# A change to a kernel

A Trainium2 kernel in Tile for eight cores. Each change is traced through the code before it is run; then its result is given, and at the end why.

## The inputs

From the reference program:

~~~python
kernel_name = 'mk_adj_preln_d1_adj_1024_ce7db2'
_drawn_inputs = setup_float32
def setup_float32(seed: int = 0):
    np.random.seed(seed)
    _w = jnp.asarray
    def _rec_inputs():
        import jax
        import jax.numpy as jnp
        _gk = jax.random.key(0)
        x = -0.0003929 + 0.9999 * jax.random.normal(jax.random.fold_in(_gk, 1), (32, 512, 1024), jnp.float32)
        _w = (1.0 + jnp.arange(512, dtype=jnp.float32)) ** -0.5
        _w = _w / _w.mean()
        _pij = jnp.clip(0.0078125 * _w[:, None] * _w[None, :], 0.0, 1.0)
        _a = jax.random.uniform(jax.random.fold_in(_gk, 2), (512, 512)) < _pij
        _a = jnp.logical_or(_a, jnp.swapaxes(_a, -1, -2))
        _a = jnp.logical_or(_a, jnp.eye(512, dtype=bool))
        _af = _a.astype(jnp.float32)
        _af = _af * jax.random.uniform(jax.random.fold_in(_gk, 3), (512, 512), jnp.float32, 0.05, 0.198159)
        adj = _af
        return x, adj
    x, adj = _rec_inputs()
    def _L0_gnn_setup():
        import jax, jax.numpy as jnp
        import numpy as np
        NEG_SLOPE = 0.01
        key = jax.random.key(0)
        k1, k2, k3, k4, k5 = jax.random.split(key, 5)
        B, C, N, O = (32, 512, 1024, 512)
        x = jax.random.normal(k1, (B, C, N), dtype=jnp.float32)
        wq = jax.random.normal(k2, (C,), dtype=jnp.float32) * (1.0 / np.sqrt(C))
        wk = jax.random.normal(k3, (C,), dtype=jnp.float32) * (1.0 / np.sqrt(C))
        wm = jax.random.normal(k4, (O, C), dtype=jnp.float32) * (1.0 / np.sqrt(C))
        bm = jax.random.normal(k5, (O,), dtype=jnp.float32) * 0.01
        return {'x': x, 'wq': wq, 'wk': wk, 'wm': wm, 'bm': bm}
    _L0_gnn_all = _L0_gnn_setup()
    _L0_gnn_in = {k: v for k, v in _L0_gnn_all.items() if k in ('wq', 'wk', 'bm', )}
    del _L0_gnn_all
    return {
        "x": x,
        "adj": adj,
        "L0_gnn_wq": _L0_gnn_in["wq"],
        "L0_gnn_wk": _L0_gnn_in["wk"],
        "L0_gnn_bm": _L0_gnn_in["bm"],
    }
def setup_float32(seed=0):
    import zlib
    import numpy as np
    out = dict(_drawn_inputs(seed))
    spreads = {}
    factors = {'L0_gnn_wq': 8.0, 'L0_gnn_wk': 8.0, 'L0_gnn_bm': 6.631}
    for name, (base, spread) in spreads.items():
        noise = np.random.default_rng([zlib.crc32(name.encode()), seed]).standard_normal(out[name].shape)
        drawn = base * np.exp(spread * noise) if base else spread * noise
        out[name] = jnp.asarray(drawn.astype(out[name].dtype))
    for name, factor in factors.items():
        out[name] = (out[name] * factor).astype(out[name].dtype)
    return out
def setup_inputs():
    return {k: jnp.asarray(v).astype(jnp.bfloat16) for k, v in setup_float32(0).items()}
~~~

## The kernel

This version passes the check below.

~~~python
from concourse import mybir, bass
from concourse.libnrt import CoreAddress, logical_to_physical_core_id, get_dma_mask_from_physical
from concourse.masks import make_identity
BF, F32 = mybir.dt.bfloat16, mybir.dt.float32
ALU = mybir.AluOpType
ACT = mybir.ActivationFunctionType
AX = mybir.AxisListType
ENG = mybir.EngineType
NB, CT, NT, OT, N = 4, 4, 8, 4, 1024
NSLOT = 3
SLOPE = 0.01
def input_shard_spec():
    return {"x": (("core_a", "core_b", "hbm"), None, None)}
def route(arm, r):
    me = arm.logical % 8
    phys = logical_to_physical_core_id(arm.logical - me + r, arm.node_id_4)
    at = CoreAddress.from_physical(phys)
    mask = get_dma_mask_from_physical(arm.pa.phys, phys)
    return dict(pid=at.pnc, routing_id=at.rid, dma_engine_mask=mask)
def lanes(arm, r):
    return bin(route(arm, r)["dma_engine_mask"]).count("1")
def kernel(tc, ins, outs):
    nc = tc.nc
    x, out = ins["x"], outs[0]
    with (
        tc.sbuf_pool(name="const", bufs=1) as cp,
        tc.sbuf_pool(name="data", bufs=2) as dp,
        tc.sbuf_pool(name="small", bufs=4) as sp,
        tc.psum_pool(name="pz", bufs=2) as pz,
        tc.psum_pool(name="py", bufs=2) as py,
        tc.psum_pool(name="pm", bufs=1) as pm,
    ):
        land = [[cp.tile([128, N], BF, name=f"land{s}_{t}") for t in range(NSLOT)] for s in range(7)]
        flat = [t[:] for s in land for t in s]
        with tc.collective(replica_groups=[list(range(8))], shared_outs=flat, sems=8 * NSLOT) as cc:
            with tc.manual_schedule(engines={ENG.PE, ENG.DVE, ENG.Activation, ENG.Pool}):
                body(tc, nc, ins, out, x, cp, dp, sp, pz, py, pm, land, flat, cc)
def body(tc, nc, ins, out, x, cp, dp, sp, pz, py, pm, land, flat, cc):
    V, S, P = nc.vector, nc.scalar, nc.tensor
    xs = [cp.tile([128, CT, N], BF, name=f"x{b}") for b in range(NB)]
    adj = cp.tile([128, OT, 512], BF, name="adj")
    rows = cp.tile([12, 128], BF, name="rows")
    def load0(c):
        nc.sync.dma_start(out=xs[0][:, c], in_=x[0, c * 128:(c + 1) * 128, :])
    def load_adj(h):
        nc.sync.dma_start(out=adj[:, 2 * h:2 * h + 2], in_=ins["adj"][h * 256:(h + 1) * 256, :].rearrange("(t p) c -> p t c", p=128))
    load0(0)
    for i, k in enumerate(("L0_gnn_wq", "L0_gnn_wk", "L0_gnn_bm")):
        nc.sync.dma_start(out=rows[i * 4:(i + 1) * 4, :], in_=ins[k][:].rearrange("(t p) -> t p", p=128))
    load0(1)
    load_adj(0)
    load0(2)
    load0(3)
    load_adj(1)
    for b in range(1, NB):
        nc.sync.dma_start(out=xs[b][:], in_=x[b].rearrange("(t p) n -> p t n", p=128))
    identf = cp.tile([128, 128], F32, name="identf")
    make_identity(nc, identf[:])
    ident = cp.tile([128, 128], BF, name="ident")
    ones = cp.tile([128, 128], BF, name="ones")
    mhalf = cp.tile([128, CT], F32, name="mhalf")
    warm = cp.tile([128, 1], F32, name="warm")
    V.memset(mhalf[:], -0.5)
    S.activation(warm[:], mhalf[:, 0:1], ACT.Exp)
    V.memset(ones[:], 1.0)
    H, Y, E, ST = {}, {}, {}, {}
    def stats(b, c):
        if b not in ST:
            ST[b] = {k: sp.tile([128, CT] + w, F32, name=k, bufs=2) for k, w in (("mv", [2]), ("ve", []), ("nm", []), ("rs", []), ("nmr", []))}
        st = sp.tile([128, 2, 6], F32, name="bnst")
        for i in range(2):
            V.bn_stats(out=st[:, i], in_=xs[b][:, c, i * 512:(i + 1) * 512])
        V.bn_aggr(out=ST[b]["mv"][:, c], in_=st[:])
    def hid_dve(b, c):
        if b not in H:
            H[b] = dp.tile([128, CT, N], BF, name="h")
        V.tensor_scalar(H[b][:, c], xs[b][:, c], ST[b]["rs"][:, c:c + 1], ST[b]["nmr"][:, c:c + 1], ALU.mult, ALU.add)
        V.tensor_scalar(H[b][:, c], H[b][:, c], 0.0, None, ALU.max)
    def rsq(b, c0, c1, fast=False):
        t, s, G = ST[b], slice(c0, c1), nc.gpsimd
        W = V if fast else G
        W.tensor_scalar(t["ve"][:, s], t["mv"][:, s, 1], 1e-5, None, ALU.add)
        W.tensor_scalar(t["nm"][:, s], t["mv"][:, s, 0], -1.0, None, ALU.mult)
        G.tensor_tensor(t["rs"][:, s], t["ve"][:, s], mhalf[:, s], ALU.pow)
        G.tensor_tensor(t["nmr"][:, s], t["nm"][:, s], t["rs"][:, s], ALU.mult)
    def hid(b, c):
        if b not in H:
            H[b] = dp.tile([128, CT, N], BF, name="h")
        S.activation(H[b][:, c], xs[b][:, c], ACT.Relu, bias=ST[b]["nmr"][:, c:c + 1], scale=ST[b]["rs"][:, c:c + 1])
    def qk(b):
        E[b] = {}
        ps = pm.tile([128, NT, 2], F32, name="misc")
        for n in range(NT):
            for c in range(CT):
                P.matmul(ps[:, n], H[b][:, c, n * 128:(n + 1) * 128], wqk[:, c], start=c == 0, stop=c == CT - 1)
        qk_fin(b, ps)
    def qk_fin(b, ps):
        t = sp.tile([128, NT, 2], F32, name="qksb", bufs=2)
        V.tensor_copy(out=t[:], in_=ps[:])
        m = sp.tile([128, 1], F32, name="qmp", bufs=2)
        V.tensor_reduce(out=m[:], in_=t[:, :, 0], axis=AX.X, op=ALU.max)
        E[b].update(qk=t, m=m)
    def qmax_pe(b):
        ps = pm.tile([128, 128], F32, name="misc")
        P.transpose(ps[:], E[b]["m"][:].to_broadcast([128, 128]), identf[:])
        E[b]["T"] = ps
    def qmax(b):
        e, t = E[b], E[b]["qk"]
        g = sp.tile([128, 1], F32, name="qmg", bufs=2)
        V.tensor_reduce(out=g[:], in_=e["T"][:], axis=AX.X, op=ALU.max)
        tm = sp.tile([128, NT], F32, name="tm", bufs=2)
        V.tensor_scalar(tm[:], t[:, :, 1], g[:], 0.0, ALU.add, ALU.max)
        nq = sp.tile([128, 2], F32, name="nq", bufs=2)
        V.tensor_scalar(nq[:, 0:1], g[:], -1.0, None, ALU.mult)
        V.tensor_scalar(nq[:, 1:2], g[:], -SLOPE, None, ALU.mult)
        d = sp.tile([128, NT], BF, name="dcol", bufs=2)
        S.activation(d[:], tm[:], ACT.Exp, scale=SLOPE - 1.0)
        e.update(nq=nq, d=d)
    def qexp(b):
        e, t = E[b], E[b]["qk"]
        a = sp.tile([128, NT], F32, name="acol", bufs=2)
        S.activation(a[:], t[:, :, 0], ACT.Exp, bias=e["nq"][:, 0:1])
        cc_ = sp.tile([128, NT], F32, name="ccol", bufs=2)
        S.activation(cc_[:], t[:, :, 0], ACT.Exp, bias=e["nq"][:, 1:2], scale=SLOPE)
        e.update(a=a, c=cc_)
    def bcast(b, col, name, fast=False):
        e = E[b]
        e[name] = dp.tile([128, N], BF, name=name)
        ps = pm.tile([128, NT, 128], BF, name="bc")
        for n in range(NT):
            P.transpose(ps[:, n], e[col][:, n:n + 1].to_broadcast([128, 128]), ident[:])
        if fast:
            V.tensor_copy(out=e[name][:], in_=ps[:].rearrange("p t m -> p (t m)"))
        else:
            S.copy(out=e[name][:], in_=ps[:].rearrange("p t m -> p (t m)"))
    def soft(b, n):
        e = E[b]
        e[n] = dp.tile([128, N], BF, name=f"e{n}")
        V.tensor_scalar(e[n][:], e["D"][:], e["c"][:, n:n + 1], e["a"][:, n:n + 1], ALU.mult, ALU.max)
    def psum_e(b, k):
        e = E[b]
        if k < 4:
            e["s", k] = dp.tile([128, N], BF, name=f"s{k}", bufs=1)
            V.tensor_tensor(e["s", k][:], e[2 * k][:], e[2 * k + 1][:], ALU.add)
        else:
            i, j = {4: (0, 1), 5: (2, 3), 6: (0, 2)}[k]
            V.tensor_tensor(e["s", i][:], e["s", i][:], e["s", j][:], ALU.add)
    def den(b, terms):
        ps = pm.tile([128, NT], F32, name="misc")
        for j in range(NT):
            for i, t in enumerate(terms):
                P.matmul(ps[:, j:j + 1], t[:, j * 128:(j + 1) * 128], ones[:, 0:1], start=i == 0, stop=i == len(terms) - 1)
        rf = sp.tile([128, NT], F32, name="rcolf", bufs=2)
        V.reciprocal(rf[:], ps[:])
        r = sp.tile([128, NT], BF, name="rcol", bufs=2)
        V.tensor_copy(out=r[:], in_=rf[:])
        E[b]["r"] = r
    def ypair(b, half, p, part=None):
        if p == 0 and part in (None, 0):
            Y[b, half] = dp.tile([128, NT, 256], BF, name=f"y{half}")
        if part in (None, 0):
            Y["ps"] = py.tile([128, 2, 256], F32, name="ypsum")
        ps = Y["ps"]
        for i in range(2) if part is None else [part]:
            n = 2 * p + i
            for c in range(CT):
                P.matmul(ps[:, i], H[b][:, c, n * 128:(n + 1) * 128], wT[:, c, half * 256:(half + 1) * 256],
                         start=c == 0, stop=c == CT - 1)
        if part in (None, 1):
            S.copy(out=Y[b, half][:, 2 * p:2 * p + 2], in_=ps[:])
    def main(b, o, hooks={}):
        z = pz.tile([128, N], F32, name="z")
        y = Y[b, o // 2]
        for n in range(NT):
            for f in hooks.get(n, ()):
                f()
            for i in range(2):
                s = slice(i * 512, (i + 1) * 512)
                P.matmul(z[:, s], y[:, n, (o % 2) * 128:(o % 2 + 1) * 128], E[b][n][:, s], start=n == 0, stop=n == NT - 1)
        return z
    def fin1(b, o, z):
        t = dp.tile([128, N], BF, name="t", bufs=4)
        V.tensor_tensor(t[:], z[:], E[b]["R"][:], ALU.mult)
        S.activation(t[:], t[:], ACT.Relu, bias=bm[:, o:o + 1])
        return t
    def fin3(b, o, t):
        V.tensor_tensor(t[:], t[:], xs[b][:, o], ALU.add)
    def ship(b, o, t):
        k = b * OT + o
        slot = k % NSLOT
        for arm in tc.SwitchCoreId([ENG.Pool, ENG.SP], n=128):
            me = arm.logical % 8
            if me:
                if k >= NSLOT:
                    cc.wait_inc(cc.sems[7 * NSLOT + slot], lanes_from0(arm, me), acquire_for_writing=[], block_collective=True)
                cc.remote_dma(land[me - 1][slot][:], t[:], remote_sem=cc.sems[(me - 1) * NSLOT + slot], **route(arm, 0))
                continue
            if k == 0:
                cc.wait_entry_barrier(synchronizes=flat)
            nc.sync.dma_start(out=out[b, o * 128:(o + 1) * 128, :], in_=t[:])
            for s in range(1, 8):
                buf = land[s - 1][slot]
                cc.wait_inc(cc.sems[(s - 1) * NSLOT + slot], lanes(arm, s), acquire=[buf[:]])
                nc.sync.dma_start(out=out[s * NB + b, o * 128:(o + 1) * 128, :], in_=buf[:])
            if k + NSLOT < NB * OT:
                for s in range(1, 8):
                    cc.remote_sem_update(cc.sems[7 * NSLOT + slot], release=[land[s - 1][slot][:]], **route(arm, s))
    def lanes_from0(arm, me):
        return lanes(arm, 0)
    wT = cp.tile([128, CT, 512], BF, name="wT")
    wqk = cp.tile([128, CT, 2], BF, name="wqk")
    bm = cp.tile([128, OT], F32, name="bm")
    def wtrans(h):
        ps = py.tile([128, CT, 256], BF, name="ypsum")
        for c in range(CT):
            for t in range(2):
                P.transpose(ps[:, c, t * 128:(t + 1) * 128], adj[:, 2 * h + t, c * 128:(c + 1) * 128], ident[:])
        S.copy(out=wT[:, :, h * 256:(h + 1) * 256], in_=ps[:])
    stats(0, 0)
    rsq(0, 0, 1)
    V.tensor_copy(out=ident[:], in_=identf[:])
    stats(0, 1)
    rsq(0, 1, 2)
    wtrans(0)
    ps = pm.tile([128, 12], BF, name="misc")
    P.transpose(ps[:], rows[:], ident[:12, :12])
    hid(0, 0)
    stats(0, 2)
    rsq(0, 2, 3)
    hid(0, 1)
    stats(0, 3)
    rsq(0, 3, 4, True)
    V.tensor_copy(out=wqk[:], in_=ps[:, 0:8].rearrange("p (j c) -> p c j", j=2))
    V.tensor_copy(out=bm[:], in_=ps[:, 8:12])
    hid(0, 2)
    hid_dve(0, 3)
    E[0] = {}
    psq = pm.tile([128, NT, 2], F32, name="misc")
    za = [pz.tile([128, 4, 256], F32, name="z") for _ in range(2)]
    def ya_c(c):
        for n in range(NT):
            P.matmul(za[n // 4][:, n % 4], H[0][:, c, n * 128:(n + 1) * 128], wT[:, c, 0:256], start=c == 0 and n % 2 == 0, stop=c == CT - 1 and n % 2 == 1)
    def qk_c(c):
        for n in range(NT):
            P.matmul(psq[:, n], H[0][:, c, n * 128:(n + 1) * 128], wqk[:, c], start=c == 0 and n == 0, stop=c == CT - 1 and n == NT - 1)
    ya_c(0)
    qk_c(0)
    ya_c(1)
    qk_c(1)
    qk_c(2)
    ya_c(2)
    qk_c(3)
    stats(1, 0)
    stats(1, 1)
    rsq(1, 0, 2)
    qk_fin(0, psq)
    wtrans(1)
    qmax_pe(0)
    ya_c(3)
    qmax(0)
    qexp(0)
    Y[0, 0] = dp.tile([128, NT, 256], BF, name="y0")
    ypair(0, 1, 0)
    for i in range(2):
        S.copy(out=Y[0, 0][:, 4 * i:4 * i + 2], in_=za[i][:, 0:2])
    bcast(0, "d", "D", True)
    for i in range(2):
        S.copy(out=Y[0, 0][:, 4 * i + 2:4 * i + 4], in_=za[i][:, 2:4])
    for n in range(NT):
        soft(0, n)
    ypair(0, 1, 1)
    ypair(0, 1, 2)
    ypair(0, 1, 3)
    hid(1, 0)
    hid(1, 1)
    stats(1, 2)
    stats(1, 3)
    rsq(1, 2, 4)
    for b in range(NB):
        nx, n2 = b + 1 < NB, b + 2 < NB
        if b == 0:
            z = main(b, 0, {6: [lambda: den(0, [E[0][n] for n in range(NT)])]})
            hid(1, 2)
            z1 = main(b, 1, {2: [lambda: bcast(0, "r", "R")]})
            stats(2, 0)
            stats(2, 1)
            t = fin1(b, 0, z)
            hid(1, 3)
            stats(2, 2)
            rsq(2, 0, 3)
            fin3(b, 0, t)
            ship(b, 0, t)
            stats(2, 3)
            rsq(2, 3, 4)
            t = fin1(b, 1, z1)
            z = main(b, 2, {2: [lambda: qk(1)], 5: [lambda: qmax_pe(1)]})
            qmax(1)
            qexp(1)
            fin3(b, 1, t)
            ship(b, 1, t)
            ypair(1, 0, 0)
            bcast(1, "d", "D")
            t = fin1(b, 2, z)
            ypair(1, 0, 1)
            soft(1, 0)
            soft(1, 1)
            fin3(b, 2, t)
            ship(b, 2, t)
            for n in range(2, 8):
                soft(1, n)
            z = main(b, 3)
            hid(2, 0)
            hid(2, 1)
            psum_e(1, 0)
            t = fin1(b, 3, z)
            ypair(1, 0, 2)
            hid(2, 2)
            ypair(1, 0, 3)
            hid(2, 3)
            fin3(b, 3, t)
            ship(b, 3, t)
            for k in range(1, 7):
                psum_e(1, k)
            continue
        if b == 1:
            ypair(b, 1, 0)
            ypair(b, 1, 1)
        den(b, [E[b]["s", 0]])
        hooks = {4: [lambda: bcast(b, "r", "R")]}
        if nx:
            hooks[2] = [lambda: qk(b + 1)]
            hooks[6] = [lambda: qmax_pe(b + 1), lambda: qmax(b + 1), lambda: qexp(b + 1)]
        z = main(b, 0, hooks)
        t = fin1(b, 0, z)
        if b > 1:
            ypair(b, 1, 0)
            ypair(b, 1, 1)
        if n2:
            stats(b + 2, 0)
            stats(b + 2, 1)
        fin3(b, 0, t)
        ship(b, 0, t)
        if n2:
            stats(b + 2, 2)
            stats(b + 2, 3)
            rsq(b + 2, 0, 4)
        z = main(b, 1, {3: [lambda: bcast(b + 1, "d", "D")]} if nx else {})
        if nx:
            soft(b + 1, 0)
            soft(b + 1, 1)
        t = fin1(b, 1, z)
        ypair(b, 1, 2)
        if nx:
            soft(b + 1, 2)
            soft(b + 1, 3)
        fin3(b, 1, t)
        ypair(b, 1, 3)
        ship(b, 1, t)
        z = main(b, 2)
        if nx:
            for n in range(4, 8):
                soft(b + 1, n)
        t = fin1(b, 2, z)
        if nx:
            ypair(b + 1, 0, 0)
            psum_e(b + 1, 0)
            psum_e(b + 1, 1)
        fin3(b, 2, t)
        if nx:
            ypair(b + 1, 0, 1)
            psum_e(b + 1, 2)
        if n2:
            for c in range(4):
                hid(b + 2, c)
        ship(b, 2, t)
        z = main(b, 3)
        if nx:
            for k in range(3, 7):
                psum_e(b + 1, k)
        t = fin1(b, 3, z)
        if nx:
            ypair(b + 1, 0, 2)
        fin3(b, 3, t)
        if nx:
            ypair(b + 1, 0, 3)
        ship(b, 3, t)
~~~

## The check

Each version is built for the chip and then run in the instruction-level simulator with its race detector on. The run must end, and the outputs must be finite and agree with the reference within bounds. A version can fail by a data race, a semaphore race, a deadlock, NaN or inf, wrong values, a read of memory that it has not written, or a refusal by the build. The simulator fills memory that was never written with NaN and refuses most reads of bytes that still belong to an earlier tile. Tile gives a tile its slot at its first write; tiles of one tag take their slots in the order in which the code first writes them, while other ready work may be reordered; a deadlock over slots is found when the kernel is built.

## Change 1, to the kernel above

~~~diff
--- before.py
+++ after.py
@@ -87,13 +87,15 @@
         if b not in H:
             H[b] = dp.tile([128, CT, N], BF, name="h")
         S.activation(H[b][:, c], xs[b][:, c], ACT.Relu, bias=ST[b]["nmr"][:, c:c + 1], scale=ST[b]["rs"][:, c:c + 1])
-    def qk(b):
+    def qk(b, later=False):
         E[b] = {}
         ps = pm.tile([128, NT, 2], F32, name="misc")
         for n in range(NT):
             for c in range(CT):
                 P.matmul(ps[:, n], H[b][:, c, n * 128:(n + 1) * 128], wqk[:, c], start=c == 0, stop=c == CT - 1)
-        qk_fin(b, ps)
+        E[b]["ps"] = ps
+        if not later:
+            qk_fin(b, ps)
     def qk_fin(b, ps):
         t = sp.tile([128, NT, 2], F32, name="qksb", bufs=2)
         V.tensor_copy(out=t[:], in_=ps[:])
@@ -198,7 +200,7 @@
             if k == 0:
                 cc.wait_entry_barrier(synchronizes=flat)
             nc.sync.dma_start(out=out[b, o * 128:(o + 1) * 128, :], in_=t[:])
-            for s in range(1, 8):
+            for s in (1, 3, 5, 4, 7, 2, 6):
                 buf = land[s - 1][slot]
                 cc.wait_inc(cc.sems[(s - 1) * NSLOT + slot], lanes(arm, s), acquire=[buf[:]])
                 nc.sync.dma_start(out=out[s * NB + b, o * 128:(o + 1) * 128, :], in_=buf[:])
@@ -274,52 +276,57 @@
     hid(1, 0)
     hid(1, 1)
     stats(1, 2)
-    stats(1, 3)
-    rsq(1, 2, 4)
+    rsq(1, 2, 3)
     for b in range(NB):
         nx, n2 = b + 1 < NB, b + 2 < NB
         if b == 0:
-            z = main(b, 0, {6: [lambda: den(0, [E[0][n] for n in range(NT)])]})
-            hid(1, 2)
-            z1 = main(b, 1, {2: [lambda: bcast(0, "r", "R")]})
+            z = main(b, 0, {3: [lambda: den(0, [E[0][n] for n in range(NT)])],
+                            7: [lambda: hid(1, 2), lambda: bcast(0, "r", "R")]})
+            stats(1, 3)
+            rsq(1, 3, 4)
+            hid(1, 3)
             stats(2, 0)
+            z1 = main(b, 1, {6: [lambda: qk(1, True)]})
+            t = fin1(b, 0, z)
+            qk_fin(1, E[1]["ps"])
+            qmax_pe(1)
             stats(2, 1)
-            t = fin1(b, 0, z)
-            hid(1, 3)
-            stats(2, 2)
-            rsq(2, 0, 3)
+            rsq(2, 0, 2)
             fin3(b, 0, t)
             ship(b, 0, t)
+            qmax(1)
+            qexp(1)
+            stats(2, 2)
+            rsq(2, 2, 3)
+            t = fin1(b, 1, z1)
+            z = main(b, 2, {2: [lambda: bcast(1, "d", "D")]})
             stats(2, 3)
             rsq(2, 3, 4)
-            t = fin1(b, 1, z1)
-            z = main(b, 2, {2: [lambda: qk(1)], 5: [lambda: qmax_pe(1)]})
-            qmax(1)
-            qexp(1)
+            hid(2, 0)
             fin3(b, 1, t)
             ship(b, 1, t)
+            for n in range(4):
+                soft(1, n)
+            t = fin1(b, 2, z)
             ypair(1, 0, 0)
-            bcast(1, "d", "D")
-            t = fin1(b, 2, z)
             ypair(1, 0, 1)
-            soft(1, 0)
-            soft(1, 1)
+            for n in range(4, 8):
+                soft(1, n)
             fin3(b, 2, t)
             ship(b, 2, t)
-            for n in range(2, 8):
-                soft(1, n)
+            hid(2, 1)
+            hid(2, 2)
+            for k in range(3):
+                psum_e(1, k)
             z = main(b, 3)
-            hid(2, 0)
-            hid(2, 1)
-            psum_e(1, 0)
+            hid(2, 3)
             t = fin1(b, 3, z)
             ypair(1, 0, 2)
-            hid(2, 2)
             ypair(1, 0, 3)
-            hid(2, 3)
+            psum_e(1, 3)
             fin3(b, 3, t)
             ship(b, 3, t)
-            for k in range(1, 7):
+            for k in range(4, 7):
                 psum_e(1, k)
             continue
         if b == 1:
@@ -331,12 +338,13 @@
             hooks[2] = [lambda: qk(b + 1)]
             hooks[6] = [lambda: qmax_pe(b + 1), lambda: qmax(b + 1), lambda: qexp(b + 1)]
         z = main(b, 0, hooks)
+        if n2:
+            stats(b + 2, 0)
         t = fin1(b, 0, z)
         if b > 1:
             ypair(b, 1, 0)
             ypair(b, 1, 1)
         if n2:
-            stats(b + 2, 0)
             stats(b + 2, 1)
         fin3(b, 0, t)
         ship(b, 0, t)
@@ -347,14 +355,13 @@
         z = main(b, 1, {3: [lambda: bcast(b + 1, "d", "D")]} if nx else {})
         if nx:
             soft(b + 1, 0)
-            soft(b + 1, 1)
         t = fin1(b, 1, z)
         ypair(b, 1, 2)
-        if nx:
-            soft(b + 1, 2)
-            soft(b + 1, 3)
+        ypair(b, 1, 3)
+        if nx:
+            for n in range(1, 4):
+                soft(b + 1, n)
         fin3(b, 1, t)
-        ypair(b, 1, 3)
         ship(b, 1, t)
         z = main(b, 2)
         if nx:
~~~

### Trace

1. The diff, in order.
 - `qk` gains `later`. It stores the PSUM tile (pool `pm`, tag `misc`, one slot) as `E[b]["ps"]` and skips `qk_fin` when `later` is true.
 - In `ship`, core 0 drains senders in the order `(1, 3, 5, 4, 7, 2, 6)`; this touches `land`, the arrival semaphores and `out`.
 - Before the loop, `stats(1, 3)` goes and `rsq(1, 2, 4)` becomes `rsq(1, 2, 3)`.
 - The `b == 0` body is reordered: den, R, the batch-1 chain, batch-2 stats and hid, soft and partial sums. Tags `misc`, `bc`, `z`, `h`, `e{n}`, `s{k}`, `mv` and its kin are involved.
 - For `b >= 1`, `stats(b + 2, 0)` moves before `fin1`, `ypair(b, 1, 3)` moves up, and `soft(b + 1, 1)` moves after `fin1`.

2. Does delaying `qk_fin` let `misc` be rewritten, or lock its single slot? The sequence of `misc` tiles by first write is now: T of batch 0 (`qmax_pe(0)`), `den(0)` at hook 3 of `main(0, 0)`, `qk(1, True)` at hook 6 of `main(0, 1)`, T of batch 1, then `den(1)`.
 - T of batch 0 is read by `qmax(0)`, issued before the loop.
 - `den(0)` is read by `V.reciprocal`, issued inside hook 3.
 - The `qk(1)` tile is read by `V.tensor_copy(out=t[:], in_=ps[:])` in `qk_fin(1, E[1]["ps"])`, and the next line is `qmax_pe(1)`.
 - T of batch 1 is read in `qmax(1)`, after `ship(0, 0)` and before any other `misc`.
 Every reader precedes the next writer in code, so nothing waits on its own future. The name `E[1]["ps"]` is set inside `qk`, after `E[b] = {}`, and `qmax_pe` only adds keys. `qk_fin` sets `qk` and `m` before `qmax_pe` reads `E[b]["m"]`.

3. Could the four engines, whose order is fixed by `manual_schedule`, wait in a circle around this? PE: `main(0,0)`, `main(0,1)` with qk(1) at n=6, the T transpose, `main(0,2)`. The T transpose waits for DVE's reduce. DVE before that: `stats(1,3)`, `stats(2,0)`, the multiply of `fin1(0,0)`, then qk_fin. That multiply needs z of `main(0,0)` and R, both from PE work before `main(0,1)` plus one ACT copy. qk_fin needs qk(1), which PE issues before the T transpose. All edges point backwards in code.

4. Does qk(1) find all of H[1]? It reads c = 0..3. `hid(1,0)` and `hid(1,1)` stand before the loop; `hid(1, 2)` is in hook 7 of `main(0, 0)`; `hid(1, 3)` follows `rsq(1, 3, 4)`, before `main(b, 1, ...)`. Column 2 of `rs`/`nmr` comes from `rsq(1, 2, 3)`, column 3 from `stats(1, 3)` and `rsq(1, 3, 4)`. All four chunks are written, each after its own statistics.

5. den(0) at n=3 rather than n=6, in an open z group: is a bank shared? Per partition, `z` is 4096 bytes, two banks, times two slots: four. `ypsum` takes two, `misc` one, `bc` one (8*128*2 = 2048 bytes): eight in all. den's `start` flag clears bits only in the `misc` bank. qk(1) at hook 6 also writes only `misc`, so the z partial sums keep their bits. den reads `E[0][n]` for n = 0..7; all eight `soft(0, n)` are issued before the loop. Within den each column finishes its eight terms before the next column's start, so clearing the bank harms no open group; qk closes each n the same way.

6. R: hook 7 runs `hid(1, 2)` then `bcast(0, "r", "R")`. `E[0]["r"]` exists from hook 3. The `bc` slot held batch 0's D transposes, read by the DVE copy of `bcast(0, "d", "D", True)` before the loop. `fin1(0, 0, z)` reads R after the ACT copy. The later `bcast(1, "d", "D")` at n=2 of `main(0,2)` needs `E[1]["d"]`, set by `qmax(1)` just before; its `bc` predecessor is read by the R copy.

7. z slots: z(0,0) takes the slot of `za[0]`, z1 that of `za[1]`; both were copied to `Y[0, 0]` before the loop. `main(b, 2)` needs z(0,0) released: `fin1(b, 0, z)` comes earlier. `main(b, 3)` needs z1 released: `fin1(b, 1, z1)` comes before `main(b, 2)`. `fin1(b, 2, z)` follows `main(b, 2)` and uses the rebound name `z`, which is right.

8. Batch 2 statistics, columns: `stats(2,0)`, `stats(2,1)`, `rsq(2, 0, 2)`; `stats(2, 2)`, `rsq(2, 2, 3)`; `stats(2, 3)`, `rsq(2, 3, 4)`. Columns 0..3 are each covered once. `hid(2, 0)` needs column 0 only. H[2] takes H[0]'s slot, last read by `ypair(0, 1, 3)` before the loop. hid(2,1), (2,2), (2,3) follow; qk(2) is in b=1. ST[2] reuses ST[0], read last by `hid(0, 2)` and `hid_dve(0, 3)`.

9. Softmax tiles for batch 1: `soft(1, 0..3)` after main(0,2), where D is written, then 4..7. Each `e{n}` has two slots, so E[1] displaces nothing. `psum_e(1, 0..2)` uses e0..e5; `psum_e(1, 3)` uses e6, e7; then k = 4, 5, 6 combine s0+s1, s2+s3, s0+s2. The order is sound, and `den(1, [s0])` comes after. `ypair(1, 0, 0..3)` completes `Y[1, 0]` before `main(1, 0)`.

10. The drain order in `ship`: (1,3,5,4,7,2,6) is a permutation of 1..7. Semaphore `(s - 1) * NSLOT + slot` and buffer `land[s - 1][slot]` still go together, with lanes(arm, s). For k=0 slot 0, s=3 waits on semaphore 6; k=15 is slot 0 as well. Could a circle arise between cores? Sender s at k>=3 waits for core 0's acknowledgement of k-3, which is issued once core 0 has drained all seven at k-3. Those arrivals depend only on sends of k-3, so order cannot close a loop. The acknowledgements still follow, with `release` on each buffer; for k=12, 15 < 16 sends one, for k=13 none. Two increments cannot meet one wait, since each sender owns its semaphore and needs the acknowledgement to reuse the slot.

11. Pool also carries ship. `rsq(2, 2, 3)` now follows `ship(0, 0)`, which may block Pool for remote data. Ship(0,0) needs fin3(0,0), already ahead on DVE, and no remote core needs this core's later work for k=0. `t` has four slots, each shipped before its slot's next use.

12. b=1: `stats(3, 0)` before `fin1` writes ST[3]["mv"] into ST[1]'s slot, last read by `rsq(1, 3, 4)` on Pool before `ship(0,0)`. It closes. b=2, 3 skip it through `n2`. `ypair(b, 1, 3)` now precedes `fin3`; its `ypsum` slot was freed by the copy of `ypair(b, 1, 1)`, and `main(b, 2)` still follows. H[3] is written after it. In b=1, `soft(2, n)` 0, then 1..3, then 4..7 covers eight; E[2] reuses E[0], last read by `main(0, 3)`.

13. Operands: no new instruction form or dtype appears, and no tile grows; the tile held longer is PSUM `misc`, already counted.

14. Weighing: no fault was found. The riskiest new access is the delayed read of the `qk(1)` tile in the single `misc` slot; it is closed by `qk_fin(1, E[1]["ps"])` standing directly before `qmax_pe(1)`. The forecast is that the version passes, with a small remainder for cross-core waits.

Verdict before the run: it passes the check (chance of passing: 93 in 100).

### Result

The version passed the check.

## Why change 1 passed

A near version read memory that it had not written, or went out of bounds:

~~~text
concourse.bass_interp.WorkerFailure: Worker process crashed during simulation: 1 (exit code 1), 2 (exit code 1), 3 (exit code 1), 4 (exit code 1), 5 (exit code 1), 6 (exit code 1), 7 (exit code 1), 8 (exit code 1)
Worker 1 raised RuntimeError: Attempt to read data for sbuf tensor h_415 (id: 77) accessed memory that's uninitialized
(The other workers' errors are in this exception's `raised`, and on stderr.)
~~~

From that version to this one:

~~~diff
--- before.py
+++ after.py
@@ -285,8 +285,8 @@
             stats(1, 3)
             rsq(1, 3, 4)
+            hid(1, 3)
             stats(2, 0)
             z1 = main(b, 1, {6: [lambda: qk(1, True)]})
             t = fin1(b, 0, z)
-            hid(1, 3)
             qk_fin(1, E[1]["ps"])
             qmax_pe(1)
~~~

`qk(1, True)` now runs at hook 6 of `main(b, 1, ...)` and reads `H[b][:, c, ...]` for c = 0 to 3. All four chunks of batch 1's `h` must therefore be written earlier in the code. `hid(1, 0)` and `hid(1, 1)` stand before the loop, and `hid(1, 2)` is in hook 7 of `main(b, 0, ...)`. The fourth write is held by `hid(1, 3)`, directly after `rsq(1, 3, 4)` and before `z1 = main(b, 1, ...)`.

The near version had `hid(1, 3)` after that `main` and after `fin1(b, 0, z)`. Its hook thus read chunk 3 of batch 1's tile with no write before it. Tile tracks dependences from earlier accesses in the traced code, so a later write cannot hold back an earlier read. Batch 1 is only the second tile of tag `h`, which has two slots, so its slot held nothing older. That fits "Attempt to read data for sbuf tensor h_415" being called uninitialized rather than another tile's bytes. The message names the tensor but not the instruction; the reader is likely the c = 3 matmul in `qk`.

The deciding rule is the code's write-before-read order, joined to the simulator's check on unwritten memory. In the old kernel `hid(1, 3)` preceded `main(b, 2, ...)`, whose hook held `qk(1)`. A chip run of either version: not run.

The trace in hindsight. The forecast was right. Step 4 decided it: it placed all four `hid(1, c)` before the hook that reads them, the very order the near version broke. Step 10 says too much where each acknowledgement comes once core 0 "has drained all seven": its `release=[land[s - 1][slot][:]]` names only that sender's buffer, which leaves the argument against a circle intact. Step 11 gives no reason for "may block Pool for remote data". Core 0's data waits are not the reason: they are `cc.wait_inc` without `block_collective=True`, which only declare a count and hold no engine. What can hold is core 0's `cc.remote_sem_update`, since its `release=` places it after the copy out of `buf`, and that copy does wait for the arrival. At k = 0 the senders skip their blocking wait through `if k >= NSLOT`, and that wait is for acknowledgements in any case. Its conclusion stands. The slot, bank, semaphore and column counts of the other steps recount correctly. The pass settles, for the simulator, the doubt about cross-core waits; it settles nothing for the chip.

To carry over. When a consumer is moved earlier into a hook, list every chunk that its inner loop reads and check that each chunk's producer stands before the hook in the code, because Tile cannot order a read after a write traced later.
